# A change to a kernel

A Trainium2 kernel in Tile for eight cores. Each change is traced through the code before it is run; then its result is given, and at the end why.

## The inputs

From the reference program:

~~~python
kernel_name = 'mk_macaron_d2_jaxref_r8_5faf2a'
~~~

The reference program's inputs, by name, type and shape, before any split over the cores:

~~~text
L0_attn_x: bfloat16 [4, 512, 128]
L0_attn_W_DQ: bfloat16 [128, 32]
L0_attn_W_UQ: bfloat16 [32, 128]
L0_attn_W_QR: bfloat16 [32, 64]
L0_attn_W_DKV: bfloat16 [128, 32]
L0_attn_W_UK: bfloat16 [32, 128]
L0_attn_W_UV: bfloat16 [32, 128]
L0_attn_W_KR: bfloat16 [128, 4]
L0_attn_W_O: bfloat16 [128, 128]
L0_ffn_router_w: bfloat16 [128, 8]
L0_ffn_expert_bias: bfloat16 [8]
L0_ffn_w1: bfloat16 [8, 128, 128]
L0_ffn_w2: bfloat16 [8, 128, 128]
L0_ffn_w3: bfloat16 [8, 128, 128]
L0_ffn_sw1: bfloat16 [128, 128]
L0_ffn_sw2: bfloat16 [128, 128]
L0_ffn_sw3: bfloat16 [128, 128]
L1_attn_gate_W: bfloat16 [1152, 128]
L1_attn_value_W: bfloat16 [128, 128]
L1_attn_gamma: bfloat16 [128]
L1_attn_beta: bfloat16 [128]
L1_ffn_W_in: bfloat16 [2040, 128]
L1_ffn_b_in: bfloat16 [2040]
L1_ffn_W_out: bfloat16 [128, 2040]
~~~

## The kernel

This version passes the check below. Parts that the changes do not touch are left out, as marked.

~~~python
import numpy as np
import ml_dtypes
import concourse.bass as bass
from concourse import mybir
F32 = mybir.dt.float32
BF16 = mybir.dt.bfloat16
I32 = mybir.dt.int32
ALU = mybir.AluOpType
ACTF = mybir.ActivationFunctionType
AX = mybir.AxisListType
GROUPS = [list(range(8))]
SHIFTS = (0, -32, -16, -4, -1, 1, 4, 16, 32)
BIG = float(2 ** 20)
SCALE = float(1.0 / np.sqrt(np.float32(12.0)))
HALO = 32
LIM = 76.0 ** 2
def input_shard_spec():
    return {"L0_attn_x": (("core_a", "core_b"), None, None)}
def _tables():
    inv = 10000.0 ** (-np.arange(0, 4, 2, dtype=np.float64) / 4)
    pos = np.arange(512, dtype=np.float64)
    ang = pos[:, None] * inv
# ... lines 23 to 32 left out
    blk = lambda t, k: t[:, 128 * k:128 * (k + 1)]
    rope = []
    for order in ((3, 0, 2, 1), (2, 1, 0, 0)):
        q = np.concatenate([blk(tq, k) for k in order[:2]], 1)
        k_ = np.concatenate([blk(tk, k) for k in order], 1)
        rope.append(np.tile(np.concatenate([q, k_], 1), (4, 1)))
# ... lines 39 to 43 left out
    def anc(n):
        out = []
        while n > 0:
            p = (n - 1) // 2
            out.append((p, (n - 1) % 2))
            n = p
        return out
    for n in range(255):
        dst, col = (pa, n) if n < 127 else (pb, n - 127)
# ... lines 53 to 56 left out
        dst[127, col] = -BIG * ones
# ... lines 58 to 64 left out
    sel = np.stack([np.tile([1.0, 0.0], (128, 1)), np.tile([0.0, 1.0], (128, 1))])
    keep = np.tril(np.ones((128, 128)))
    one, nil = np.ones((128, 128)), np.zeros((128, 128))
    masks = []
    for lay in (((keep, one, one, one), (nil, keep, nil, nil)), ((keep, one, nil, one), (nil, keep, one, nil))):
        masks.append(np.concatenate([np.concatenate(r, 1) for r in lay], 1))
    amask = (np.stack(masks) - 1.0) * 1e30
    return const, rope, sel, amask
def kernel(tc, ins, outs):
# ... lines 74 to 81 left out
    pid = nc.partition_id()
    hid = pid % 2
    V, A, G, PE = nc.vector, nc.scalar, nc.gpsimd, nc.tensor
    def nosync(later, earlier):
        tc.add_manual_dep(
            later.ins, earlier.ins.name,
            mybir.DependencyInfo(mybir.DependencyClass.NoSync, mybir.DependencyReason.DATA),
            reason="psum group order",
        )
# ... lines 91 to 95 left out
    ):
        def wt(shape, dt, name):
            return wp.tile(shape, dt, name=name)
        def bank(shape, dt, name):
            return bp.tile(shape, dt, name=name, tag="bk")
        def st(shape, dt, name, bufs=4):
            return sp.tile(shape, dt, name=name, tag=name.split("@")[0], bufs=bufs)
        wz = wt([128, 512], BF16, "wz")
# ... lines 104 to 113 left out
        ident = const[:, 0:128]
        halfI = const[:, 128:256]
# ... lines 116 to 120 left out
        rw = wt([128, 8], BF16, "rw")
        nc.sync.dma_start(out=rw[:], in_=ins["L0_ffn_router_w"][:, :])
        eb = wt([128, 8], BF16, "eb")
# ... lines 124 to 126 left out
        def wload(t, n, e0):
            nc.sync.dma_start(out=t[:, e0:e0 + 4, :], in_=ins["L0_ffn_w" + n][e0:e0 + 4, :, :].rearrange("e d h -> d e h"))
# ... lines 129 to 135 left out
        wkr = wt([128, 4], BF16, "wkr")
        wuq = wt([32, 128], BF16, "wuq")
# ... lines 138 to 154 left out
        brow = wt([16, 128], BF16, "brow")
        bin_d = ins["L1_ffn_b_in"][:]
        for c, off in ((0, 0), (1, 127)):
# ... lines 158 to 170 left out
        gw = wt([128, 9, 128], BF16, "gw")
        nc.sync.dma_start(out=gw[:], in_=ins["L1_attn_gate_W"][:, :].rearrange("(n e) d -> e n d", n=9))
        vw = wt([128, 128], BF16, "vw")
# ... lines 174 to 178 left out
        rwh = wt([128, 8], BF16, "rwh")
        A.mul(rwh[:], rw[:], 0.5)
        hF = [wt([128, 128], BF16, "hF%d" % i) for i in range(4)]
        for i in range(4):
            V.memset(hF[i][96:128, :], 1.0)
        wuqp = wt([32, 16, 32], BF16, "wuqp")
        V.memset(wuqp[:], 0.0)
        wk = wt([128, 16, 32], BF16, "wk")
# ... lines 187 to 191 left out
        n_warm = [0]
        def warm(n, after=None):
            ps = bank([128, 512], F32, "warm%d" % n_warm[0])
            n_warm[0] += 1
            for _ in range(n):
                m = PE.matmul(ps[:], lhsT=wz[:, 0:128], rhs=wz[:], start=True, stop=True)
                if after is not None:
                    nosync(m, after)
        warm(8)
        last = {}
        def ln_stats(x, name):
            s6 = st([128, 6], F32, "s6@" + name)
            mv = st([128, 2], F32, "mv@" + name)
            rs = st([128, 1], F32, "rs@" + name)
            V.bn_stats(s6[:], x)
            V.bn_aggr(mv[:], s6[:])
            V.tensor_scalar(rs[:], mv[:, 1:2], 1e-5, None, op0=ALU.add)
            G.tensor_tensor(rs[:], rs[:], neghalf[:], op=ALU.pow)
            return mv, rs
        last = {}
        def dum(n, cols=256):
            ps = bank([128, 512], F32, "dum%d" % n_warm[0])
            n_warm[0] += 1
            for _ in range(n):
                PE.matmul(ps[:, 0:cols], lhsT=wz[:, 0:128], rhs=wz[:, 0:cols], start=True, stop=True)
        def ln_h(x, name, stats=None):
            mv, rs = stats or ln_stats(x, name)
            xm = st([128, 128], BF16, "xm@" + name)
            V.tensor_scalar(xm[:], x, mv[:, 0:1], None, op0=ALU.subtract)
            dg = st([128, 128], BF16, "dg@" + name)
            V.tensor_scalar(dg[:], ident, rs[:], None, op0=ALU.mult)
            return xm, dg
        def ln_t(xd, name, dst=None, rows=128):
            ps = bank([128, 128], F32, "hTp@" + name)
            PE.matmul(ps[0:rows, :], lhsT=xd[0][:, 0:rows], rhs=xd[1][:], start=True, stop=True)
            if dst is None:
                dst = st([128, 128], BF16, "hT@" + name)[:]
            last[name] = A.copy(dst[0:rows], ps[0:rows, :])
            return dst
        def ln_T(x, name, dst=None, prio=0, rows=128):
            with tc.high_priority(offset=prio):
                return ln_t(ln_h(x, name), name, dst, rows)
        def gating(hT, name):
            lg = bank([128, 8], F32, name + "_lg")
            PE.matmul(lg[:], lhsT=hT, rhs=rwh[:], start=True, stop=True)
            mx = st([128, 1], F32, "mx@" + name)
            V.tensor_reduce(mx[:], lg[:], axis=AX.X, op=ALU.max, negate=True)
            th = st([128, 8], F32, "th@" + name)
            A.activation(th[:], lg[:], ACTF.Tanh, bias=mx[:])
            om = st([128, 8], F32, "om@" + name)
            V.tensor_scalar(om[:], th[:], -1.0, 1.0, op0=ALU.mult, op1=ALU.add)
            V.reciprocal(om[:], om[:])
            ex = st([128, 8], F32, "ex@" + name)
            sm = st([128, 2], F32, "sm@" + name)
            V.scalar_tensor_tensor(ex[:], th[:], 1.0, om[:], op0=ALU.add, op1=ALU.mult, accum_out=sm[:, 0:1])
            tb = st([128, 8], F32, "tb@" + name)
            V.scalar_tensor_tensor(tb[:], eb[:], sm[:, 0:1], ex[:], op0=ALU.mult, op1=ALU.add)
            V.reciprocal(sm[:, 1:2], sm[:, 0:1])
            top = st([128, 8], F32, "top@" + name)
            V.max(top[:], tb[:])
            sc = st([128, 8], F32, "sc@" + name)
            V.tensor_scalar(sc[:], ex[:], sm[:, 1:2], None, op0=ALU.mult)
            wg = st([128, 8], BF16, "wg@" + name)
            V.scalar_tensor_tensor(wg[:], tb[:], top[:, 1:2], sc[:], op0=ALU.is_ge, op1=ALU.mult)
            return wg
        PEM = {mybir.EngineType.PE}
        def acc(t, name):
            return ap.tile([128, 512], F32, name=name, tag="acc%d" % t)
        def keep(a, n, cols=256):
            for _ in range(n):
                PE.matmul(a[:, 512 - cols:512], lhsT=wz[:, 0:128], rhs=wz[:, 0:cols], start=False, stop=False, skip_group_check=True)
        def moe_pair(xs, hT2, name, xos, ln, order, k=0):
            hts = [hT2[:, 128 * t:128 * t + 128] for t in range(2)]
            xd = [ln_h(xs[t], "%s%d" % (ln, t)) for t in range(2)]
            wgs = []
            for t in range(2):
                ln_t(xd[t], "%s%d" % (ln, t), hts[t])
                dum(2, 128)
            wgs.append(gating(hts[0], name + "g0"))
            y = [acc(t, "%s_y%d" % (name, t)) for t in range(2)]
            gg = {}
            def AB(t, e0):
                nm = "%s%d%d" % (name, t, e0)
                aps = bank([128, 4, 128], F32, nm + "a")
                bps = bank([128, 4, 128], F32, nm + "b")
                for j in range(4):
                    PE.matmul(aps[:, j, :], lhsT=w1[:, e0 + j, :], rhs=hts[t], start=True, stop=True)
                for j in range(4):
                    PE.matmul(bps[:, j, :], lhsT=w3[:, e0 + j, :], rhs=hts[t], start=True, stop=True)
                sa = st([128, 4, 128], BF16, "sa4@" + nm, 4)
                A.activation(sa[:], aps[:], ACTF.Silu)
                g = st([128, 4, 128], BF16, "gg4@" + nm, 4)
                V.tensor_tensor(g[:], sa[:], bps[:], op=ALU.mult)
                gg[t, e0] = g
            def E8():
                ab = bank([128, 2, 256], F32, name + "ab8")
                PE.matmul(ab[:, 0, :], lhsT=w1[:, 8, :], rhs=hT2[:, :], start=True, stop=True)
                PE.matmul(ab[:, 1, :], lhsT=w3[:, 8, :], rhs=hT2[:, :], start=True, stop=True)
                sa = st([128, 256], BF16, "sa8@" + name, 2)
                A.activation(sa[:], ab[:, 0, :], ACTF.Silu)
                g = st([128, 256], BF16, "gg8@" + name, 2)
                V.tensor_tensor(g[:], sa[:], ab[:, 1, :], op=ALU.mult)
                return g
            def RW(t, e0, E=V):
                nm = "%s%d%d" % (name, t, e0)
                rp = bank([128, 4, 128], F32, nm + "r")
                for j in range(4):
                    PE.matmul(rp[:, j, :], lhsT=wgs[t][:, e0 + j:e0 + j + 1].to_broadcast([128, 128]), rhs=ident, start=True, stop=True)
                R = st([128, 4, 128], BF16, "R@" + nm, 4)
                A.copy(R[:], rp[:])
                g = gg[t, e0]
                E.tensor_tensor(g[:], g[:], R[:], op=ALU.mult)
            def Y(t, e0):
                for j in range(4):
                    PE.matmul(y[t][:, 0:128], lhsT=gg[t, e0][:, j, :], rhs=w2[:, e0 + j, :], start=False, stop=(e0 == 4 and j == 3), skip_group_check=True)
            AB(0, 0)
            wgs.append(gating(hts[1], name + "g1"))
            AB(*order[0])
            AB(*order[1])
            RW(0, 0, G)
            RW(0, 4, G)
            AB(1, 4)
# ... lines 314 to 325 left out
            with tc.high_priority(offset=60):
                V.scalar_tensor_tensor(xos[1], y[1][:, 0:128], 0.5, xs[1], op0=ALU.mult, op1=ALU.add)
        def flat(a):
            return a.rearrange("p a d -> p (a d)")
        x0 = [flat(xall[:, bass.ds(3 - hid, 1), :]), flat(xall[:, bass.ds(hid, 1), :])]
        x1 = [wt([128, 128], F32, "x1_%d" % t) for t in range(2)]
# ... lines 332 to 334 left out
        G.tensor_copy(wuqp[:, :, 0:8], wuq[:].rearrange("p (h d) -> p h d", h=16))
        qr_v = wqr[:].rearrange("p (h i e) -> p h i e", h=16, i=2)
        for i in range(2):
            for a in range(2):
                base = 8 + 8 * i + 4 * a
                for r in range(2):
                    G.tensor_copy(wuqp[:, :, base + r:base + 4:2], qr_v[:, :, i, :])
        G.memset(brow[0:8, 127:128], 1.0)
        kr16 = wt([128, 2, 8], BF16, "kr16")
        for m in range(4):
            G.tensor_copy(kr16[:, :, 2 * m:2 * m + 2], wkr[:].rearrange("p (i e) -> p i e", i=2))
        G.tensor_copy(wk[:, :, 8:24], kr16[:].rearrange("p i c -> p (i c)").unsqueeze(1).to_broadcast([128, 16, 16]))
# ... lines 347 to 363 left out
        hT = wt([128, 256], BF16, "hTa")
        winT = wt([128, 2, 8, 128], BF16, "winT")
        woutT = wt([128, 2, 8, 128], BF16, "woutT")
        win2 = wt([128, 2, 8, 128], BF16, "win2")
        def wtr(kind, c, q, act=False):
            ps = bank([128, 4, 128], BF16, "wtr%s%d%d" % (kind, c, q))
            for p in range(4):
                o = 255 * (4 * q + p) + 127 * c
                PE.transpose(ps[:, p, :], win2[:, c, 4 * q + p, :] if kind == "i" else wout[:, o:o + 128], ident)
            (A.copy if act else V.tensor_copy)((winT if kind == "i" else woutT)[:, c, 4 * q:4 * q + 4], ps[:])
        def w2sub(c):
            for q in range(4):
                G.tensor_tensor(win2[:, c, 2 * q:2 * q + 2, 0:127], win[:, c, 2 * q:2 * q + 2, 0:127],
                                win[:, c, 2 * q:2 * q + 2, 127:128].to_broadcast([128, 2, 127]), op=ALU.subtract)
        w2sub(0)
# ... lines 379 to 381 left out
        QT = wt([128, 4, 256], BF16, "QT")
        QD = wt([128, 4, 128], BF16, "QD")
        KT = wt([128, 4, 256], BF16, "KT")
        KP = wt([128, 4, 256], BF16, "KP")
        hP = wt([128, 256], BF16, "hP")
        def proj(dst, col, w, src, tab, name):
            ps = bank([128, 4, 128], F32, name)
            for g in range(4):
                PE.matmul(ps[:, g, :], lhsT=w[:, 128 * g:128 * g + 128], rhs=src, start=True, stop=True)
            return V.tensor_tensor(dst[:, :, col:col + 128], ps[:], tab.unsqueeze(1).to_broadcast([128, 4, 128]), op=ALU.mult)
        def vproj(src, kb0, name):
            ps = bank([128, 2, 128], F32, name)
            for j in range(2):
                PE.matmul(ps[:, j, :], lhsT=src[:, 128 * j:128 * j + 128], rhs=wv[:], start=True, stop=True)
            V.tensor_copy(vext[:, kb0:kb0 + 2, :, 0:8], ps[:].rearrange("p j (h d) -> p j h d", h=16))
        o0t = acc(0, "oacc0")
        o0 = o0t[:, 0:144].rearrange("p (h c) -> p h c", h=16)
        o1 = ap.tile([128, 2, 16, 9], F32, name="oacc1", tag="acc1")
        def S(K, kc, Q, qc, half, name):
            pss = [bank([128, 4, 128], F32, name + "%d" % (2 * half + i)) for i in range(2)]
            for g in range(4):
                for i in range(2):
                    r = 2 * half + i
                    PE.matmul(pss[i][:, g, :],
                              lhsT=K[32 * r:32 * r + 32, g, kc:kc + 128],
                              rhs=Q[32 * r:32 * r + 32, g, qc:qc + 128], start=True, stop=True)
            pts = []
            for i in range(2):
                pt = st([128, 4, 128], BF16, "pt@" + name + "%d" % (2 * half + i), 10)
                e_ = A.activation(pt[:], pss[i][:], ACTF.Exp, scale=SCALE)
                if "exp" not in last:
                    nosync(e_, pl)
                last["exp"] = e_
                pts.append(pt)
            return pts
        def PV(pts, half, o, kb):
            for i in range(2):
                for g in range(4):
                    h = 4 * g + 2 * half + i
                    PE.matmul(o[:, h, :], lhsT=pts[i][:, g, :], rhs=vext[:, kb, h, :], start=False, stop=False, skip_group_check=True)
        sq = wt([128, 4, 768], BF16, "sq")
# ... lines 423 to 426 left out
        with tc.manual_schedule(engines={mybir.EngineType.PE, mybir.EngineType.DVE, mybir.EngineType.Pool}):
            def kp(t):
                proj(KT, 128 * t, wk_f, hT[:, 128 * t:128 * t + 128], rope[:, 256 + 128 * t:384 + 128 * t], "kp%d" % t)
            def qp(t):
                proj(QT, 128 * t, wq, hT[:, 128 * t:128 * t + 128], rope[:, 128 * t:128 * t + 128], "qp%d" % t)
            xd0 = ln_h(x1[0][:], "ln20")
            xd1 = ln_h(x1[1][:], "ln21")
            dum(2, 512)
# ... lines 435 to 440 left out
            with tc.collective(replica_groups=GROUPS, shared_outs=[e[:] for e in evs], sems=2) as cc:
                incs = [cc.remote_dma_broadcast_einops(evs[t][:], hT[:, 128 * t:128 * t + 128], remote_sem=cc.sems[t], repeat="R p f -> S p R f")
                        for t in range(2)]
                for t in range(2):
                    cc.wait_inc(cc.sems[t], incs[t], acquire=[evs[t][:]])
            pl = A.preload_act_table_set("exp_and_others")
            nosync(pl, last["ln21"])
            w2sub(1)
            def mask(pts):
                for pt in pts:
                    V.tensor_tensor(pt[:], pt[:], tri.unsqueeze(1).to_broadcast([128, 4, 128]), op=ALU.mult)
# ... lines 452 to 464 left out
            sh = (pid // 2) * 2 + 1 - hid
# ... lines 466 to 477 left out
            V.tensor_copy(hP[:, 128:256], es[:, 1, :])
            vproj(hP, 2, "vpp")
            for g in range(4):
                G.tensor_tensor(sq[:, g, 0:256], QT[:, g, :], QT[:, g, :], op=ALU.mult)
            for g in range(4):
                G.tensor_tensor(sq[:, g, 256:512], KT[:, g, :], KT[:, g, :], op=ALU.mult)
            mask(ss0)
            mask(ss1)
            d0 = S(KP, 0, QD, 0, 0, "aD")
# ... lines 487 to 489 left out
            V.tensor_tensor(sq[:, :, 512:768], KP[:], KP[:], op=ALU.mult)
# ... lines 491 to 496 left out
            lp0 = S(KP, 128, QT, 0, 0, "aLp")
            PV(d0, 0, o1[:, 1], 2)
# ... lines 499 to 504 left out
            lp1 = S(KP, 128, QT, 0, 1, "aLp")
            PV(d1, 1, o1[:, 1], 2)
# ... lines 507 to 509 left out
            PV(lp0, 0, o0, 3)
            PV(lp1, 1, o0, 3)
        flag = nc.values_load(cnt[0:1, 0:1], min_val=0, max_val=16)
# ... lines 513 to 564 left out
        x2 = wt([128, 2, 128], F32, "x2")
        gwT = wt([128, 9, 128], BF16, "gwT")
        vwT = wt([128, 128], BF16, "vwT")
        with tc.manual_schedule(engines={mybir.EngineType.PE, mybir.EngineType.Activation}):
# ... lines 569 to 576 left out
            for t in (1, 0):
                PE.matmul(pr[:, t, :], lhsT=oT[:, 128 * t:128 * t + 128], rhs=wo[:], start=True, stop=True)
            for t in (1, 0):
                slot = hid if t == 0 else 1 - hid
                V.tensor_tensor(flat(x2[:][:, bass.ds(slot, 1), :]), pr[:, t, :], x1[t][:], op=ALU.add)
# ... lines 582 to 593 left out
            dum(4, 512)
        with tc.manual_schedule(engines=PEM):
            moe_pair([x2[:, t, :] for t in range(2)], hT3, "m2", [x3[t][:] for t in range(2)], "ln3", ((0, 4), (1, 0)))
        def fff_pair(xs, name, hs, outs_, k0, stats=None):
            y = [acc(t, "%s_y%d" % (name, t)) for t in range(2)]
            hts, lg, act = {}, {}, {}
            def L(t, q, c):
                p = bank([128, 4, 128], F32, "%s%d%d%d" % (name, t, q, c))
                first = None
                for j in range(4):
                    m = PE.matmul(p[:, j, :], lhsT=winT[:, c, 4 * q + j, :], rhs=hts[t], start=(j == 0), stop=False, skip_group_check=True)
                    if first is None:
                        first = m
                    else:
                        nosync(m, first)
                lg[t, q, c] = p
            def D(t, q):
                dec = st([128, 4, 128], BF16, "dec@%s%d%d" % (name, t, q), 4)
                V.tensor_scalar(dec[:], lg[t, q, 0][:], 0.0, None, op0=ALU.is_gt)
                act[t, q] = st([128, 2, 4, 128], BF16, "act@%s%d%d" % (name, t, q), 4)
                return dec
            def P(t, q, c, dec):
                PE.matmul(lg[t, q, c][:], lhsT=(pathA, pathB)[c], rhs=dec[:], start=False, stop=True, skip_group_check=True)
                A.activation(act[t, q][:, c], lg[t, q, c][:], ACTF.Silu)
            def Y(t, q, c):
                for j in range(4):
                    PE.matmul(y[t][:, 0:128], lhsT=act[t, q][:, c, j, :], rhs=woutT[:, c, 4 * q + j, :],
                              start=(q == 0 and j == 0 and c == 0), stop=(q == 1 and j == 3 and c == 1), skip_group_check=True)
            def res(t):
                with tc.high_priority(offset=60):
                    V.scalar_tensor_tensor(outs_[t], y[t][:, 0:128], 0.5, xs[t], op0=ALU.mult, op1=ALU.add)
# ... lines 625 to 665 left out
        x4 = [wt([128, 128], F32, "x4_%d" % t) for t in range(2)]
        with tc.manual_schedule(engines=PEM):
            fff_pair([x3[t][:] for t in range(2)], "f1", hF[0:2], [x4[t][:] for t in range(2)], 7)
        for q in (1,):
# ... lines 670 to 672 left out
            V.tensor_copy(gwT[:, 4:8], ps[:])
        ps = bank([128, 2, 128], BF16, "gvTp")
        PE.transpose(ps[:, 0, :], gw[:, 8, :], ident)
        PE.transpose(ps[:, 1, :], vw[:], ident)
        V.tensor_copy(gwT[:, 8, :], ps[:, 0, :])
        V.tensor_copy(vwT[:], ps[:, 1, :])
        vx = wt([128, 256 + 2 * HALO], BF16, "vx")
        edge = wt([128, 2 * HALO], BF16, "edge")
        edges = wt([128, 8, 2 * HALO], BF16, "edges")
        ORDER = (1, 2, 3, 4, 5, 6, 7, 8)
        hts = []
        for t in range(2):
            hT = ln_T(x4[t][:], "ln5%d" % t, prio=150)
# ... lines 686 to 688 left out
            src = vps[:, 0:HALO] if t == 0 else vps[:, 128 - HALO:128]
            V.tensor_copy(edge[:, HALO * t:HALO * t + HALO], src)
            V.tensor_copy(vx[:, HALO + 128 * t:HALO + 128 * t + 128], vps[:])
        with tc.collective(replica_groups=GROUPS, shared_outs=[edges[:]], sems=1) as cc:
            (recv,) = cc.sems
            inc = cc.remote_dma_broadcast_einops(edges[:], edge[:], remote_sem=recv, repeat="R p f -> S p R f")
            cc.wait_inc(recv, inc, acquire=[edges[:]])
        ths = []
        xb4 = []
        for t in range(2):
            th = wt([128, 9, 128], BF16, "gth%d" % t)
            ths.append(th)
            for q in range(2):
                gp = bank([128, 4, 128], F32, "gp%d%d" % (t, q))
                for j in range(4):
                    PE.matmul(gp[:, j, :], lhsT=gwT[:, ORDER[4 * q + j], :], rhs=hts[t], start=True, stop=True)
                A.activation(th[:, 4 * q:4 * q + 4, :], gp[:], ACTF.Tanh, scale=0.5)
            gp = bank([128, 128], F32, "gp%d2" % t)
            PE.matmul(gp[:], lhsT=gwT[:, 0, :], rhs=hts[t], start=True, stop=True)
# ... lines 708 to 711 left out
        ex_ = edges[:, bass.ds((pid // 2) * 2 + 1 - hid, 1), :].rearrange("p a f -> p (a f)")
        V.tensor_copy(vx[:, 0:HALO], ex_[:, HALO:2 * HALO])
        V.tensor_copy(vx[:, HALO + 256:2 * HALO + 256], ex_[:, 0:HALO])
        x5 = [wt([128, 128], F32, "x5_%d" % t) for t in range(2)]
        o = [acc(t, "go%d" % t) for t in range(2)]
        pgs = [wt([128, 9, 128], BF16, "pg%d" % t) for t in range(2)]
        base = [HALO, HALO + 128]
        def vsum(t, ns, first=False):
            for n in ns:
                c0 = base[t] + SHIFTS[n]
                PE.matmul(o[t][:, 0:128], lhsT=vx[:, c0:c0 + 128], rhs=halfI, start=(first and n == ns[0]), stop=False, skip_group_check=True)
        def prod(t, n0):
            v0 = vx[:, base[t] + SHIFTS[n0]:base[t] + SHIFTS[n0] + 128]
            v2 = bass.AP(tensor=v0.tensor, offset=v0.offset, ap=[list(v0.ap[0]), [SHIFTS[n0 + 1] - SHIFTS[n0], 2], [1, 128]])
            V.tensor_tensor(pgs[t][:, n0 - 1:n0 + 1, :], ths[t][:, n0 - 1:n0 + 1, :], v2, op=ALU.mult)
        def psum(t, slots, last_=False):
            for i in slots:
                PE.matmul(o[t][:, 0:128], lhsT=pgs[t][:, i, :], rhs=halfI, start=False, stop=(last_ and i == slots[-1]), skip_group_check=True)
        near = ((0, 5, 6, 7, 8), (0, 1, 2, 3, 4))
        far = ((1, 2, 3, 4), (5, 6, 7, 8))
        with tc.manual_schedule(engines=PEM):
            for t in range(2):
                vsum(t, near[t], True)
                V.tensor_tensor(pgs[t][:, 8, :], ths[t][:, 8, :], vx[:, base[t]:base[t] + 128], op=ALU.mult)
                for n in near[t][1::2]:
                    prod(t, n)
                psum(t, (8,) + tuple(n - 1 for n in near[t][1:]))
            keep(o[0], 4)
            for t in range(2):
                vsum(t, far[t])
                for n in far[t][0::2]:
                    prod(t, n)
                psum(t, tuple(n - 1 for n in far[t]), True)
        with tc.manual_schedule(engines={mybir.EngineType.DVE}):
            def sx(x, nm_):
                s6 = st([128, 6], F32, "s6@" + nm_)
                V.bn_stats(s6[:], x)
                return s6
            def ag(s6, nm_):
                mv = st([128, 2], F32, "mv@" + nm_)
                V.bn_aggr(mv[:], s6[:])
                return mv
            def rsq(mv, nm_):
                rs = st([128, 1], F32, "rs@" + nm_)
                V.tensor_scalar(rs[:], mv[:, 1:2], 1e-5, None, op0=ALU.add)
                G.tensor_tensor(rs[:], rs[:], neghalf[:], op=ALU.pow)
                return rs
            us = [st([128, 128], F32, "u@%d" % t, 2) for t in range(2)]
            def mku(t, mv):
                V.scalar_tensor_tensor(us[t][:], o[t][:, 0:128], mv[:, 0:1], gam[:], op0=ALU.subtract, op1=ALU.mult)
            def mkx(t, rs):
                V.scalar_tensor_tensor(x5[t][:], us[t][:], rs[:], xb4[t][:], op0=ALU.mult, op1=ALU.add)
            def mkm(t, mv):
                xm = st([128, 128], BF16, "xm@f2n%d" % t)
                V.tensor_scalar(xm[:], x5[t][:], mv[:, 0:1], None, op0=ALU.subtract)
                return xm
            def mkd(t, rs):
                dg = st([128, 128], BF16, "dg@f2n%d" % t)
                V.tensor_scalar(dg[:], ident, rs[:], None, op0=ALU.mult)
                return dg
            a0 = sx(o[0][:, 0:128], "lng0")
            m0 = ag(a0, "lng0")
            a1 = sx(o[1][:, 0:128], "lng1")
            r0 = rsq(m0, "lng0")
            m1_ = ag(a1, "lng1")
            mku(0, m0)
            r1 = rsq(m1_, "lng1")
            mku(1, m1_)
            mkx(0, r0)
            a0 = sx(x5[0][:], "f2n0")
            f0 = ag(a0, "f2n0")
            r0 = rsq(f0, "f2n0")
            mkx(1, r1)
            a1 = sx(x5[1][:], "f2n1")
            xm0 = mkm(0, f0)
            f1_ = ag(a1, "f2n1")
            dg0 = mkd(0, r0)
            r1 = rsq(f1_, "f2n1")
            xm1 = mkm(1, f1_)
            dg1 = mkd(1, r1)
        blocks = ((3, 1), (0, 2))
        ress = [wt([128, 128], BF16, "res%d" % t) for t in range(2)]
        with tc.manual_schedule(engines=PEM):
            fff_pair([x5[t][:] for t in range(2)], "f2", hF[2:4], [ress[t][:] for t in range(2)], 12, ((xm0, dg0), (xm1, dg1)))
        ov = out[:, :, :].rearrange("b (k q e) d -> k q b (e d)", k=4, e=2)
        allr = [wt([64, 8, 2, 128], BF16, "allr%d" % t) for t in range(2)]
        with tc.collective(replica_groups=GROUPS, shared_outs=[a[:] for a in allr], sems=2) as cc:
            incs = [cc.remote_dma_broadcast_einops(allr[t][:], ress[t][:], remote_sem=cc.sems[t], repeat="R (q e) f -> S q R e f", sizes={"e": 2})
                    for t in range(2)]
            for t in range(2):
                cc.wait_inc(cc.sems[t], incs[t], acquire=[allr[t][:]])
        for t in range(2):
            rv = allr[t][:].rearrange("q (b h) e f -> q h b (e f)", h=2)
            for h in range(2):
                (nc.sync if h == 0 else nc.scalar).dma_start(out=ov[blocks[t][h]], in_=rv[:, h])
~~~

## The check

Each version is built for the chip and then run in the instruction-level simulator with its race detector on. The run must end, and the outputs must be finite and agree with the reference within bounds. A version can fail by a data race, a semaphore race, a deadlock, NaN or inf, wrong values, a read of memory that it has not written, or a refusal by the build. The simulator fills memory that was never written with NaN and refuses most reads of bytes that still belong to an earlier tile. Tile gives a tile its slot at its first write; tiles of one tag take their slots in the order in which the code first writes them, while other ready work may be reordered; a deadlock over slots is found when the kernel is built.

## Change 1, to the kernel above

~~~diff
--- before.py
+++ after.py
@@ -231,29 +231,31 @@
         def ln_T(x, name, dst=None, prio=0, rows=128):
             with tc.high_priority(offset=prio):
                 return ln_t(ln_h(x, name), name, dst, rows)
-        def gating(hT, name):
-            lg = bank([128, 8], F32, name + "_lg")
-            PE.matmul(lg[:], lhsT=hT, rhs=rwh[:], start=True, stop=True)
-            mx = st([128, 1], F32, "mx@" + name)
-            V.tensor_reduce(mx[:], lg[:], axis=AX.X, op=ALU.max, negate=True)
-            th = st([128, 8], F32, "th@" + name)
-            A.activation(th[:], lg[:], ACTF.Tanh, bias=mx[:])
-            om = st([128, 8], F32, "om@" + name)
+        def gating(lgp, name):
+            mx = st([128, 2], F32, "mx@" + name)
+            V.tensor_reduce(mx[:], lgp[:], axis=AX.X, op=ALU.max, negate=True)
+            th = st([128, 2, 8], F32, "th@" + name)
+            for t in range(2):
+                A.activation(th[:, t, :], lgp[:, t, :], ACTF.Tanh, bias=mx[:, t:t + 1])
+            om = st([128, 2, 8], F32, "om@" + name)
             V.tensor_scalar(om[:], th[:], -1.0, 1.0, op0=ALU.mult, op1=ALU.add)
             V.reciprocal(om[:], om[:])
-            ex = st([128, 8], F32, "ex@" + name)
-            sm = st([128, 2], F32, "sm@" + name)
-            V.scalar_tensor_tensor(ex[:], th[:], 1.0, om[:], op0=ALU.add, op1=ALU.mult, accum_out=sm[:, 0:1])
-            tb = st([128, 8], F32, "tb@" + name)
-            V.scalar_tensor_tensor(tb[:], eb[:], sm[:, 0:1], ex[:], op0=ALU.mult, op1=ALU.add)
-            V.reciprocal(sm[:, 1:2], sm[:, 0:1])
-            top = st([128, 8], F32, "top@" + name)
-            V.max(top[:], tb[:])
-            sc = st([128, 8], F32, "sc@" + name)
-            V.tensor_scalar(sc[:], ex[:], sm[:, 1:2], None, op0=ALU.mult)
-            wg = st([128, 8], BF16, "wg@" + name)
-            V.scalar_tensor_tensor(wg[:], tb[:], top[:, 1:2], sc[:], op0=ALU.is_ge, op1=ALU.mult)
-            return wg
+            ex = st([128, 2, 8], F32, "ex@" + name)
+            V.scalar_tensor_tensor(ex[:], th[:], 1.0, om[:], op0=ALU.add, op1=ALU.mult)
+            sm = st([128, 2, 1], F32, "sm@" + name)
+            V.tensor_reduce(sm[:, :, 0], ex[:], axis=AX.X, op=ALU.add)
+            V.reciprocal(sm[:], sm[:])
+            sc = st([128, 2, 8], F32, "sc@" + name)
+            V.tensor_tensor(sc[:], ex[:], sm[:].to_broadcast([128, 2, 8]), op=ALU.mult)
+            tb = st([128, 2, 8], F32, "tb@" + name)
+            V.tensor_tensor(tb[:], sc[:], eb[:].unsqueeze(1).to_broadcast([128, 2, 8]), op=ALU.add)
+            top = st([128, 2, 8], F32, "top@" + name)
+            wg = st([128, 2, 8], BF16, "wg@" + name)
+            for t in range(2):
+                V.max(top[:, t, :], tb[:, t, :])
+            for t in range(2):
+                V.scalar_tensor_tensor(wg[:, t, :], tb[:, t, :], top[:, t, 1:2], sc[:, t, :], op0=ALU.is_ge, op1=ALU.mult)
+            return [wg[:, t, :] for t in range(2)]
         PEM = {mybir.EngineType.PE}
         def acc(t, name):
             return ap.tile([128, 512], F32, name=name, tag="acc%d" % t)
@@ -264,10 +266,11 @@
             hts = [hT2[:, 128 * t:128 * t + 128] for t in range(2)]
             xd = [ln_h(xs[t], "%s%d" % (ln, t)) for t in range(2)]
             wgs = []
+            lgp = bank([128, 2, 8], F32, name + "_lg")
             for t in range(2):
                 ln_t(xd[t], "%s%d" % (ln, t), hts[t])
                 dum(2, 128)
-            wgs.append(gating(hts[0], name + "g0"))
+            PE.matmul(lgp[:, 0, :], lhsT=hts[0], rhs=rwh[:], start=True, stop=True)
             y = [acc(t, "%s_y%d" % (name, t)) for t in range(2)]
             gg = {}
             def AB(t, e0):
@@ -300,17 +303,22 @@
                 R = st([128, 4, 128], BF16, "R@" + nm, 4)
                 A.copy(R[:], rp[:])
                 g = gg[t, e0]
-                E.tensor_tensor(g[:], g[:], R[:], op=ALU.mult)
+                return E.tensor_tensor(g[:], g[:], R[:], op=ALU.mult)
             def Y(t, e0):
                 for j in range(4):
                     PE.matmul(y[t][:, 0:128], lhsT=gg[t, e0][:, j, :], rhs=w2[:, e0 + j, :], start=False, stop=(e0 == 4 and j == 3), skip_group_check=True)
             AB(0, 0)
-            wgs.append(gating(hts[1], name + "g1"))
+            PE.matmul(lgp[:, 1, :], lhsT=hts[1], rhs=rwh[:], start=True, stop=True)
+            with tc.high_priority(offset=60):
+                wgs.extend(gating(lgp, name))
             AB(*order[0])
             AB(*order[1])
+            if name == "m1":
+                AB(1, 4)
             RW(0, 0, G)
-            RW(0, 4, G)
-            AB(1, 4)
+            last["rw"] = RW(0, 4, G)
+            if name != "m1":
+                AB(1, 4)
             g8 = E8()
             RW(1, 0)
             RW(1, 4)
@@ -332,18 +340,16 @@
         hT1 = wt([128, 256], BF16, "hT1")
         with tc.manual_schedule(engines=PEM):
             moe_pair(x0, hT1, "m1", [x1[t][:] for t in range(2)], "ln1", ((1, 0), (0, 4)))
-        G.tensor_copy(wuqp[:, :, 0:8], wuq[:].rearrange("p (h d) -> p h d", h=16))
+        nosync(G.tensor_copy(wuqp[:, :, 0:8], wuq[:].rearrange("p (h d) -> p h d", h=16)), last["rw"])
         qr_v = wqr[:].rearrange("p (h i e) -> p h i e", h=16, i=2)
+        wq_v = wuqp[:, :, 8:24].rearrange("p h (i a e r) -> p h i a e r", i=2, a=2, e=2)
         for i in range(2):
-            for a in range(2):
-                base = 8 + 8 * i + 4 * a
-                for r in range(2):
-                    G.tensor_copy(wuqp[:, :, base + r:base + 4:2], qr_v[:, :, i, :])
-        G.memset(brow[0:8, 127:128], 1.0)
-        kr16 = wt([128, 2, 8], BF16, "kr16")
-        for m in range(4):
-            G.tensor_copy(kr16[:, :, 2 * m:2 * m + 2], wkr[:].rearrange("p (i e) -> p i e", i=2))
-        G.tensor_copy(wk[:, :, 8:24], kr16[:].rearrange("p i c -> p (i c)").unsqueeze(1).to_broadcast([128, 16, 16]))
+            for r in range(2):
+                nosync(G.tensor_copy(wq_v[:, :, i, :, :, r], qr_v[:, :, i, :].unsqueeze(2).to_broadcast([32, 16, 2, 2])), last["rw"])
+        kr16 = wt([128, 2, 4, 2], BF16, "kr16")
+        nosync(G.tensor_copy(kr16[:], wkr[:].rearrange("p (i e) -> p i e", i=2).unsqueeze(2).to_broadcast([128, 2, 4, 2])), last["rw"])
+        G.tensor_copy(wk[:, :, 8:24], kr16[:].rearrange("p i m e -> p (i m e)").unsqueeze(1).to_broadcast([128, 16, 16]))
+        nosync(G.memset(brow[0:8, 127:128], 1.0), last["rw"])
         wdT_ps = bank([32, 2, 128], BF16, "wdT_ps")
         PE.transpose(wdT_ps[:, 0, :], wdq[:], ident)
         PE.transpose(wdT_ps[:, 1, :], wdkv[:], ident)
@@ -375,7 +381,6 @@
             for q in range(4):
                 G.tensor_tensor(win2[:, c, 2 * q:2 * q + 2, 0:127], win[:, c, 2 * q:2 * q + 2, 0:127],
                                 win[:, c, 2 * q:2 * q + 2, 127:128].to_broadcast([128, 2, 127]), op=ALU.subtract)
-        w2sub(0)
         for c in range(2):
             for q in range(2):
                 wtr("o", c, q, True)
@@ -431,7 +436,7 @@
                 proj(QT, 128 * t, wq, hT[:, 128 * t:128 * t + 128], rope[:, 128 * t:128 * t + 128], "qp%d" % t)
             xd0 = ln_h(x1[0][:], "ln20")
             xd1 = ln_h(x1[1][:], "ln21")
-            dum(2, 512)
+            dum(2, 128)
             ln_t(xd0, "ln20", hT[:, 0:128])
             dum(1, 256)
             kp(0)
@@ -445,7 +450,6 @@
                     cc.wait_inc(cc.sems[t], incs[t], acquire=[evs[t][:]])
             pl = A.preload_act_table_set("exp_and_others")
             nosync(pl, last["ln21"])
-            w2sub(1)
             def mask(pts):
                 for pt in pts:
                     V.tensor_tensor(pt[:], pt[:], tri.unsqueeze(1).to_broadcast([128, 4, 128]), op=ALU.mult)
@@ -462,6 +466,8 @@
             mask(ll1)
             ls1 = S(KT, 128, QT, 0, 1, "aLs")
             PV(ll1, 1, o0, 0)
+            for g in range(4):
+                G.tensor_tensor(sq[:, g, 0:256], QT[:, g, :], QT[:, g, :], op=ALU.mult)
             sh = (pid // 2) * 2 + 1 - hid
             ev = [e[:, bass.ds(sh, 1), :].rearrange("p a f -> p (a f)") for e in evs]
             es = wt([128, 2, 128], BF16, "es")
@@ -475,40 +481,41 @@
             PV(ls0, 0, o0, 1)
             ss1 = S(KT, 128, QT, 128, 1, "ass")
             PV(ls1, 1, o0, 1)
+            for g in range(4):
+                G.tensor_tensor(sq[:, g, 256:512], KT[:, g, :], KT[:, g, :], op=ALU.mult)
+            w2sub(0)
+            w2sub(1)
+            d0 = S(KP, 0, QD, 0, 0, "aD")
+            mask(ss0)
+            mask(ss1)
             V.tensor_copy(hP[:, 128:256], es[:, 1, :])
             vproj(hP, 2, "vpp")
-            for g in range(4):
-                G.tensor_tensor(sq[:, g, 0:256], QT[:, g, :], QT[:, g, :], op=ALU.mult)
-            for g in range(4):
-                G.tensor_tensor(sq[:, g, 256:512], KT[:, g, :], KT[:, g, :], op=ALU.mult)
-            mask(ss0)
-            mask(ss1)
-            d0 = S(KP, 0, QD, 0, 0, "aD")
+            V.tensor_tensor(sq[:, :, 512:768], KP[:], KP[:], op=ALU.mult)
             PV(ss0, 0, o1[:, 0], 1)
             d1 = S(KP, 0, QD, 0, 1, "aD")
             PV(ss1, 1, o1[:, 0], 1)
-            V.tensor_tensor(sq[:, :, 512:768], KP[:], KP[:], op=ALU.mult)
+            lp0 = S(KP, 128, QT, 0, 0, "aLp")
+            PV(d0, 0, o1[:, 1], 2)
             nps = bank([128, 6, 4, 4], F32, "nps")
             for k in range(6):
                 for g in range(4):
                     PE.matmul(nps[:, k, g, :], lhsT=sq[:, g, 128 * k:128 * k + 128], rhs=bo, start=True, stop=True)
             V.tensor_reduce(nm[:, 0, :], nps[:, 0:2].rearrange("p k g r -> p (g r) k"), axis=AX.X, op=ALU.max)
             V.tensor_reduce(nm[:, 1, :], nps[:, 2:6].rearrange("p k g r -> p (g r) k"), axis=AX.X, op=ALU.max)
-            lp0 = S(KP, 128, QT, 0, 0, "aLp")
-            PV(d0, 0, o1[:, 1], 2)
+            lp1 = S(KP, 128, QT, 0, 1, "aLp")
+            PV(d1, 1, o1[:, 1], 2)
             nT = bank([16, 2, 128], BF16, "nT")
             for k in range(2):
                 PE.transpose(nT[:, k, :], nm[:, k, :], ident)
             V.tensor_reduce(hm[:], nT[:], axis=AX.X, op=ALU.max)
             V.tensor_tensor(hm[:, 0:1], hm[:, 0:1], hm[:, 1:2], op=ALU.mult)
             V.tensor_scalar(okf[:], hm[:, 0:1], LIM, None, op0=ALU.is_le)
-            lp1 = S(KP, 128, QT, 0, 1, "aLp")
-            PV(d1, 1, o1[:, 1], 2)
+            PV(lp0, 0, o0, 3)
             cps = bank([1, 1], F32, "cps")
             PE.matmul(cps[:], lhsT=okf[:], rhs=onec[0:16, :], start=True, stop=True)
             V.tensor_copy(cnt[:], cps[:])
-            PV(lp0, 0, o0, 3)
             PV(lp1, 1, o0, 3)
+            dum(3, 512)
         flag = nc.values_load(cnt[0:1, 0:1], min_val=0, max_val=16)
         on = wt([128, 2, 128], BF16, "on")
         osb = [st([128, 16, 9], F32, "osb@%d" % t, 2) for t in range(2)]
@@ -574,11 +581,15 @@
                 if t == 1:
                     nosync(A.preload_act_table_set("silu_and_others"), tp_)
             V.tensor_copy(oT[:], oT_ps[:].rearrange("p t c -> p (t c)"))
+            dum(1, 512)
             for t in (1, 0):
                 PE.matmul(pr[:, t, :], lhsT=oT[:, 128 * t:128 * t + 128], rhs=wo[:], start=True, stop=True)
+            dum(2, 256)
             for t in (1, 0):
-                slot = hid if t == 0 else 1 - hid
-                V.tensor_tensor(flat(x2[:][:, bass.ds(slot, 1), :]), pr[:, t, :], x1[t][:], op=ALU.add)
+                for u_ in range(2):
+                    slot = hid if t == u_ else 1 - hid
+                    r_ = slice(64 * u_, 64 * u_ + 64)
+                    V.tensor_tensor(flat(x2[:][r_, bass.ds(slot, 1), :]), pr[r_, t, :], x1[t][r_, :], op=ALU.add)
             bps_ = bank([128, 16], BF16, "bT_ps")
             PE.transpose(bps_[:], brow[:], ident[0:16, 0:16])
             A.copy(win2[:, :, :, 127], bps_[:].rearrange("p (c k) -> p c k", c=2))
@@ -591,7 +602,6 @@
             A.copy(gwT[:, 0:4], ps[:])
             x3 = [wt([128, 128], F32, "x3_%d" % t) for t in range(2)]
             hT3 = wt([128, 256], BF16, "hT3")
-            dum(4, 512)
         with tc.manual_schedule(engines=PEM):
             moe_pair([x2[:, t, :] for t in range(2)], hT3, "m2", [x3[t][:] for t in range(2)], "ln3", ((0, 4), (1, 0)))
         def fff_pair(xs, name, hs, outs_, k0, stats=None):
@@ -665,83 +675,99 @@
             res(1)
         x4 = [wt([128, 128], F32, "x4_%d" % t) for t in range(2)]
         with tc.manual_schedule(engines=PEM):
-            fff_pair([x3[t][:] for t in range(2)], "f1", hF[0:2], [x4[t][:] for t in range(2)], 7)
-        for q in (1,):
             ps = bank([128, 4, 128], BF16, "gwTp1")
             for n in range(4):
                 PE.transpose(ps[:, n, :], gw[:, 4 + n, :], ident)
-            V.tensor_copy(gwT[:, 4:8], ps[:])
-        ps = bank([128, 2, 128], BF16, "gvTp")
-        PE.transpose(ps[:, 0, :], gw[:, 8, :], ident)
-        PE.transpose(ps[:, 1, :], vw[:], ident)
-        V.tensor_copy(gwT[:, 8, :], ps[:, 0, :])
-        V.tensor_copy(vwT[:], ps[:, 1, :])
+            A.copy(gwT[:, 4:8], ps[:])
+            ps = bank([128, 2, 128], BF16, "gvTp")
+            PE.transpose(ps[:, 0, :], gw[:, 8, :], ident)
+            PE.transpose(ps[:, 1, :], vw[:], ident)
+            A.copy(gwT[:, 8, :], ps[:, 0, :])
+            A.copy(vwT[:], ps[:, 1, :])
+            fff_pair([x3[t][:] for t in range(2)], "f1", hF[0:2], [x4[t][:] for t in range(2)], 5)
         vx = wt([128, 256 + 2 * HALO], BF16, "vx")
         edge = wt([128, 2 * HALO], BF16, "edge")
         edges = wt([128, 8, 2 * HALO], BF16, "edges")
         ORDER = (1, 2, 3, 4, 5, 6, 7, 8)
+        ths = []
+        xb4 = []
+        x5 = [wt([128, 128], F32, "x5_%d" % t) for t in range(2)]
+        o = [acc(t, "go%d" % t) for t in range(2)]
+        pgs = [wt([128, 9, 128], BF16, "pg%d" % t) for t in range(2)]
+        base = [HALO, HALO + 128]
+        hop = [192, -64]
+        def vtok(t, s_):
+            v0 = vx[:, base[t] + s_:base[t] + s_ + 64]
+            return bass.AP(tensor=v0.tensor, offset=v0.offset, ap=[list(v0.ap[0]), [hop[t], 2], [1, 64]])
+        def vsum(t):
+            for n in range(9):
+                PE.matmul(o[t][:, 0:128], lhsT=vtok(t, SHIFTS[n]), rhs=halfI, start=(n == 0), stop=False, skip_group_check=True)
+        def prod(t, n0):
+            v0 = vx[:, base[t] + SHIFTS[n0]:base[t] + SHIFTS[n0] + 64]
+            v2 = bass.AP(tensor=v0.tensor, offset=v0.offset, ap=[list(v0.ap[0]), [SHIFTS[n0 + 1] - SHIFTS[n0], 2], [hop[t], 2], [1, 64]])
+            sl = slice(n0 - 1, n0 + 1)
+            V.tensor_tensor(pgs[t][:, sl, :].rearrange("p s (c k) -> p s c k", c=2),
+                            ths[t][:, sl, :].rearrange("p s (c k) -> p s c k", c=2), v2, op=ALU.mult)
+        def psum(t, slots, last_=False):
+            for i in slots:
+                PE.matmul(o[t][:, 0:128], lhsT=pgs[t][:, i, :], rhs=halfI, start=False, stop=(last_ and i == slots[-1]), skip_group_check=True)
+        def two(a):
+            return a.rearrange("p (c k) -> p c k", c=2)
         hts = []
-        for t in range(2):
-            hT = ln_T(x4[t][:], "ln5%d" % t, prio=150)
+        def front(t):
+            xd = ln_h(x4[t][:], "ln5%d" % t)
+            hT = ln_t(xd, "ln5%d" % t)
             hts.append(hT)
             vps = bank([128, 128], F32, "vps%d" % t)
             PE.matmul(vps[:], lhsT=vwT[:], rhs=hT, start=True, stop=True)
-            src = vps[:, 0:HALO] if t == 0 else vps[:, 128 - HALO:128]
-            V.tensor_copy(edge[:, HALO * t:HALO * t + HALO], src)
-            V.tensor_copy(vx[:, HALO + 128 * t:HALO + 128 * t + 128], vps[:])
-        with tc.collective(replica_groups=GROUPS, shared_outs=[edges[:]], sems=1) as cc:
-            (recv,) = cc.sems
-            inc = cc.remote_dma_broadcast_einops(edges[:], edge[:], remote_sem=recv, repeat="R p f -> S p R f")
-            cc.wait_inc(recv, inc, acquire=[edges[:]])
-        ths = []
-        xb4 = []
-        for t in range(2):
+            if t == 0:
+                V.tensor_copy(edge[:, 0:HALO], vps[:, 0:HALO])
+                V.tensor_copy(edge[:, HALO:2 * HALO], vps[:, 128 - HALO:128])
+            V.tensor_copy(vtok(t, 0), two(vps[:]))
+        def gates(t):
+            hT = hts[t]
             th = wt([128, 9, 128], BF16, "gth%d" % t)
             ths.append(th)
             for q in range(2):
                 gp = bank([128, 4, 128], F32, "gp%d%d" % (t, q))
                 for j in range(4):
-                    PE.matmul(gp[:, j, :], lhsT=gwT[:, ORDER[4 * q + j], :], rhs=hts[t], start=True, stop=True)
+                    PE.matmul(gp[:, j, :], lhsT=gwT[:, ORDER[4 * q + j], :], rhs=hT, start=True, stop=True)
                 A.activation(th[:, 4 * q:4 * q + 4, :], gp[:], ACTF.Tanh, scale=0.5)
             gp = bank([128, 128], F32, "gp%d2" % t)
-            PE.matmul(gp[:], lhsT=gwT[:, 0, :], rhs=hts[t], start=True, stop=True)
+            PE.matmul(gp[:], lhsT=gwT[:, 0, :], rhs=hT, start=True, stop=True)
             A.activation(th[:, 8, :], gp[:], ACTF.Tanh, scale=0.5)
             xb = wt([128, 128], F32, "xb4_%d" % t)
             G.tensor_tensor(xb[:], x4[t][:], bet[:], op=ALU.add)
             xb4.append(xb)
-        ex_ = edges[:, bass.ds((pid // 2) * 2 + 1 - hid, 1), :].rearrange("p a f -> p (a f)")
-        V.tensor_copy(vx[:, 0:HALO], ex_[:, HALO:2 * HALO])
-        V.tensor_copy(vx[:, HALO + 256:2 * HALO + 256], ex_[:, 0:HALO])
-        x5 = [wt([128, 128], F32, "x5_%d" % t) for t in range(2)]
-        o = [acc(t, "go%d" % t) for t in range(2)]
-        pgs = [wt([128, 9, 128], BF16, "pg%d" % t) for t in range(2)]
-        base = [HALO, HALO + 128]
-        def vsum(t, ns, first=False):
-            for n in ns:
-                c0 = base[t] + SHIFTS[n]
-                PE.matmul(o[t][:, 0:128], lhsT=vx[:, c0:c0 + 128], rhs=halfI, start=(first and n == ns[0]), stop=False, skip_group_check=True)
-        def prod(t, n0):
-            v0 = vx[:, base[t] + SHIFTS[n0]:base[t] + SHIFTS[n0] + 128]
-            v2 = bass.AP(tensor=v0.tensor, offset=v0.offset, ap=[list(v0.ap[0]), [SHIFTS[n0 + 1] - SHIFTS[n0], 2], [1, 128]])
-            V.tensor_tensor(pgs[t][:, n0 - 1:n0 + 1, :], ths[t][:, n0 - 1:n0 + 1, :], v2, op=ALU.mult)
-        def psum(t, slots, last_=False):
-            for i in slots:
-                PE.matmul(o[t][:, 0:128], lhsT=pgs[t][:, i, :], rhs=halfI, start=False, stop=(last_ and i == slots[-1]), skip_group_check=True)
-        near = ((0, 5, 6, 7, 8), (0, 1, 2, 3, 4))
-        far = ((1, 2, 3, 4), (5, 6, 7, 8))
+        def mid(t):
+            V.tensor_tensor(two(pgs[t][:, 8, :]), two(ths[t][:, 8, :]), vtok(t, 0), op=ALU.mult)
         with tc.manual_schedule(engines=PEM):
-            for t in range(2):
-                vsum(t, near[t], True)
-                V.tensor_tensor(pgs[t][:, 8, :], ths[t][:, 8, :], vx[:, base[t]:base[t] + 128], op=ALU.mult)
-                for n in near[t][1::2]:
-                    prod(t, n)
-                psum(t, (8,) + tuple(n - 1 for n in near[t][1:]))
-            keep(o[0], 4)
-            for t in range(2):
-                vsum(t, far[t])
-                for n in far[t][0::2]:
-                    prod(t, n)
-                psum(t, tuple(n - 1 for n in far[t]), True)
+            dum(1, 512)
+            with tc.high_priority(offset=150):
+                front(0)
+            with tc.collective(replica_groups=GROUPS, shared_outs=[edges[:]], sems=1) as cc:
+                (recv,) = cc.sems
+                inc = cc.remote_dma_broadcast_einops(edges[:], edge[:], remote_sem=recv, repeat="R p f -> S p R f")
+                cc.wait_inc(recv, inc, acquire=[edges[:]])
+            gates(0)
+            with tc.high_priority(offset=150):
+                front(1)
+            gates(1)
+            vsum(1)
+            for n in (1, 3, 5, 7):
+                prod(1, n)
+            mid(1)
+            mid(0)
+            psum(1, tuple(range(9)), True)
+            ex_ = edges[:, bass.ds((pid // 2) * 2 + 1 - hid, 1), :].rearrange("p a f -> p (a f)")
+            V.tensor_copy(vx[:, 0:HALO], ex_[:, HALO:2 * HALO])
+            V.tensor_copy(vx[:, HALO + 256:2 * HALO + 256], ex_[:, 0:HALO])
+            dum(2, 256)
+            vsum(0)
+            for n in (1, 3, 5, 7):
+                prod(0, n)
+            psum(0, (8, 0, 1, 2, 3, 4, 5, 6, 7), True)
+            dum(8, 512)
         with tc.manual_schedule(engines={mybir.EngineType.DVE}):
             def sx(x, nm_):
                 s6 = st([128, 6], F32, "s6@" + nm_)
@@ -769,38 +795,41 @@
                 dg = st([128, 128], BF16, "dg@f2n%d" % t)
                 V.tensor_scalar(dg[:], ident, rs[:], None, op0=ALU.mult)
                 return dg
+            a1 = sx(o[1][:, 0:128], "lng1")
+            m1_ = ag(a1, "lng1")
             a0 = sx(o[0][:, 0:128], "lng0")
+            r1 = rsq(m1_, "lng1")
             m0 = ag(a0, "lng0")
-            a1 = sx(o[1][:, 0:128], "lng1")
+            mku(1, m1_)
             r0 = rsq(m0, "lng0")
-            m1_ = ag(a1, "lng1")
-            mku(0, m0)
-            r1 = rsq(m1_, "lng1")
-            mku(1, m1_)
-            mkx(0, r0)
-            a0 = sx(x5[0][:], "f2n0")
-            f0 = ag(a0, "f2n0")
-            r0 = rsq(f0, "f2n0")
             mkx(1, r1)
             a1 = sx(x5[1][:], "f2n1")
+            mku(0, m0)
+            f1_ = ag(a1, "f2n1")
+            mkx(0, r0)
+            r1 = rsq(f1_, "f2n1")
+            a0 = sx(x5[0][:], "f2n0")
+            xm1 = mkm(1, f1_)
+            f0 = ag(a0, "f2n0")
+            dg1 = mkd(1, r1)
+            r0 = rsq(f0, "f2n0")
             xm0 = mkm(0, f0)
-            f1_ = ag(a1, "f2n1")
             dg0 = mkd(0, r0)
-            r1 = rsq(f1_, "f2n1")
-            xm1 = mkm(1, f1_)
-            dg1 = mkd(1, r1)
-        blocks = ((3, 1), (0, 2))
         ress = [wt([128, 128], BF16, "res%d" % t) for t in range(2)]
         with tc.manual_schedule(engines=PEM):
-            fff_pair([x5[t][:] for t in range(2)], "f2", hF[2:4], [ress[t][:] for t in range(2)], 12, ((xm0, dg0), (xm1, dg1)))
-        ov = out[:, :, :].rearrange("b (k q e) d -> k q b (e d)", k=4, e=2)
+            fff_pair([x5[t][:] for t in (1, 0)], "f2", hF[2:4], [ress[t][:] for t in (1, 0)], 0, ((xm1, dg1), (xm0, dg0)))
+        blk = ((3, -2), (0, 2))
         allr = [wt([64, 8, 2, 128], BF16, "allr%d" % t) for t in range(2)]
         with tc.collective(replica_groups=GROUPS, shared_outs=[a[:] for a in allr], sems=2) as cc:
-            incs = [cc.remote_dma_broadcast_einops(allr[t][:], ress[t][:], remote_sem=cc.sems[t], repeat="R (q e) f -> S q R e f", sizes={"e": 2})
-                    for t in range(2)]
-            for t in range(2):
+            incs = {t: cc.remote_dma_broadcast_einops(allr[t][:], ress[t][:], remote_sem=cc.sems[t], repeat="R (q e) f -> S q R e f", sizes={"e": 2})
+                    for t in (1, 0)}
+            for t in (1, 0):
                 cc.wait_inc(cc.sems[t], incs[t], acquire=[allr[t][:]])
-        for t in range(2):
-            rv = allr[t][:].rearrange("q (b h) e f -> q h b (e f)", h=2)
-            for h in range(2):
-                (nc.sync if h == 0 else nc.scalar).dma_start(out=ov[blocks[t][h]], in_=rv[:, h])
+        for t in (1, 0):
+            for u_ in range(2):
+                b0, bs = blk[u_ if t == 0 else 1 - u_]
+                src = allr[t][32 * u_:32 * u_ + 32].rearrange("q (b h) e f -> q h b (e f)", h=2)
+                o0_ = out[:, :, :]
+                dst = bass.AP(tensor=o0_.tensor, offset=o0_.offset + (b0 * 128 + 64 * u_) * 128,
+                              ap=[[256, 32], [bs * 16384, 2], [65536, 4], [1, 256]])
+                (nc.sync if u_ == 0 else nc.scalar).dma_start(out=dst, in_=src)
~~~

### Trace

1. The diff, hunk by hunk.
   - `gating` handles both token tiles at once; its `[128,8]` `st` tiles become `[128,2,8]`, and `lgp` is one `bk` bank written at columns 0:8 and 8:16.
   - In `moe_pair`, the two router matmuls are split around `AB(0, 0)`, `AB(1, 4)` moves for m1, and `last["rw"]` is stored.
   - The Pool copies into `wuqp` and `kr16` are merged and ordered after `last["rw"]`.
   - `w2sub(0)` and `w2sub(1)`, the `sq` products, `d0`, `lp0`, `lp1` and the PVs move; some `dum` calls change.
   - `x2` is filled by 64-row halves.
   - The gwT and vwT transposes move before f1; `k0` changes.
   - The gate phase uses `vtok` with `hop = [192, -64]`; `edge` comes from t=0 alone, and tile 1 runs before the halo.
   - The normalization order, the f2 order and the output DMAs are changed.

2. Does the second `start=True` in the bank of `lgp` spoil the first logits? The flag clears bits over the bank, and the Trainium skill's PSUM page says that the data stay. Nothing accumulates in `lgp`, so columns 0:8 survive until the reduce, which follows both matmuls.

3. Is the new routing the same function? The old test compared `eb*sum + ex`; the new one compares `ex/sum + eb`. That is the old test divided by a positive sum, so the ranking is kept. `sm[:, :, 0]` receives `[128,2]` from a `[128,2,8]` reduce in F32. `V.max` still sees 8 values per call. The returned `wg[:, t, :]` is `[128,8]`, and `RW` slices one column of it. Lines 314 to 325 of `moe_pair` are left out and may also use `wgs`.

4. Can the bank order in `moe_pair` lock? The first writes are hTp, dum, hTp, dum, `lgp`, aps, bps. Only `lgp` stays open across `AB(0, 0)`; its second matmul needs no new slot. The readers of aps and bps do not wait on routing. `gg4` has four slots for four live tiles in either order. No cycle appears.

5. Are the merged Pool copies equal? The old column was `8 + 8i + 4a + r + 2e`. In `(i a e r)` with sizes 2,2,2,2 the new column is 8 + 8i + 4a + 2e + r, with source `qr_v[:, :, i, e]`: identical. The largest is 8+8+4+2+1 = 23. `kr16` at `(i, m, e)` has flat index 8i+2m+e, as before. The nosync edges join Pool to Pool and point to an earlier instruction, so they close no loop.

6. Who needs `win2` early? The old and new first reader is `wtr("i", ...)`, which transposes all 128 columns including 127. Column 127 is written by `A.copy(win2[:, :, :, 127], ...)` after the attention, so the reads follow both moved `w2sub` calls.

7. Does the earlier `sq[:, g, 0:256]` read written `QT`? It needs `qp(0)` and `qp(1)`. `ls1` just before it needs `kp(1)` and `qp(0)`; the call of `qp(1)` is in left-out lines, so this rests on an unseen line. `sq[:, g, 256:512]` reads `KT`, whose halves `ls1` and the `ll` scores already use.

8. Can the moved scores lock? Between the old `hP[:, 128:256]` copy and the old `d0` no `proj` call and no write of `QD` is printed, so `KP` and `QD` were complete before. `pt` has 10 slots. With two per `S`, `d0` takes numbers 13 and 14, reusing 3 and 4; `lp1` takes 19 and 20, reusing 9 and 10 (`ss0`). `PV(ss0)` precedes `lp1` on PE, and the PVs for the reused tiles precede the others. DVE masks wait for exps, which wait for scores and for their `pt` slots. `vproj` precedes `PV(d0, 0, o1[:, 1], 2)`. `nps` follows every `sq` write.

9. Which tokens does `x2` now hold? For hid=0, t=0 is block 3 and t=1 is block 0. Rows 0:64 give slot 0 = 3a, slot 1 = 0a; rows 64:128 give slot 0 = 0b, slot 1 = 3b. For hid=1, slot 0 = (1a, 2b) and slot 1 = (2a, 1b). Each half covers both slots, so all of `x2` is written. Operands start at partition 0 or 64 throughout, and only `pr` is PSUM.

10. Does `vx` place them rightly? The sequence for hid=0 is 3a 3b 0a 0b at columns 32, 96, 160, 224. `vtok(0, 0)` starts at 32 and hops to 224: 3a, 0b. `vtok(1, 0)` starts at 160 and hops to 96: 0a, 3b. These match the rows. With shifts, t=1 spans 96-32 = 64 to 160+32+63 = 255, inside 32..287, so no halo is read. For t=0 the span is 0 to 224+32+63 = 319, the last column of 320. `edge` takes the first 32 of 3a and the last 32 of 0b, the true ends; the halo copies swap the partner's ends as before.

11. Is every gate slot ready? `prod` for n=1,3,5,7 fills slots 0..7 and `mid` fills slot 8, before `psum(1, ...)` and `psum(0, ...)`. Both `front` calls precede `vsum(1)`, and the halo copies precede `vsum(0)`. `vsum` opens its bank with `start=(n == 0)`. The negative hop is an element step in the free dimension, partition step untouched; `prod` has three free dimensions. The matching views of `pgs` and `ths` are `[128,2,2,64]`.

12. Are the normalization names crossed? `mkx(1, r1)` and `mkx(0, r0)` each run before `r1` and `r0` are rebound to the f2n values. `us` has two slots for two tiles. f2 receives x5, ress and (xm, dg) all in order 1, 0. Its `acc0` waits for `mku(0, m0)`, which needs nothing from f2. `k0=0` enters left-out lines of `fff_pair`.

13. Do the output DMAs land? q 0..31 are rows 0..63 of a slot. t=0,u=0 uses (3,-2): h=0 to block 3, h=1 to block 1, first halves. t=0,u=1 uses (0,2): 0b, 2b. t=1,u=0: 0a, 2a. t=1,u=1: 3b, 1b. These equal step 9. Strides: 256 for two rows, 16384 per block, 65536 per batch. The four regions are disjoint and stay inside each 65536. The pattern has four dimensions and one step of -32768; the Trainium skill does not say whether that is refused. Source and destination shapes are both 32, 2, 4, 256. For semaphores, `incs[t]` is paired with `cc.sems[t]` in both loops.

14. The forecast is a pass. The riskiest new access is `vtok(1, ...)` with its backward hop, closed by `hop = [192, -64]` agreeing with the `r_` split of `x2` and with columns 64 to 255. What remains is a refusal of the four-dimensional or negative-step DMA, and the unseen place of `qp(1)`; no printed line shows either to fail.

Verdict before the run: it passes the check (chance of passing: 66 in 100).

### Result

The version was refused by the build.

~~~text
AssertionError: matmul: the stationary operand (lhsT) lowers to [[320, 128], [-64, 2], [1, 64]], which must be a [K, M] pattern with exactly one free dimension (got 3 dims including the partition dim); slice or rearrange lhsT so its free dims merge (the compiler back end: "RHS AP can only have one free dimension")
~~~

## Trying a fix

The message names the stationary operand of a matmul as `[[320, 128], [-64, 2], [1, 64]]`. The 320 is the row of `vx` (256 + 2 * HALO), and -64 is `hop[1]`, so the call is `vsum(1)`, whose `lhsT=vtok(t, SHIFTS[n])` has two free dimensions. Runs of 64 columns lie 64 apart backwards and cannot merge. `vsum(0)`, with hop 192, has the same fault. The Vector uses of `vtok` and `prod` are not under this rule, and `psum` loads contiguous 128-column blocks. A repair has to give each matmul one run. Two matmuls of 64 columns do so: rows 0:64 of `o[t]` take the first run, rows 64:128 the second. This keeps the token order, the arithmetic and the `vx` layout, without another copy or tile.

~~~diff
--- before.py
+++ after.py
@@ -702,5 +702,7 @@
         def vsum(t):
             for n in range(9):
-                PE.matmul(o[t][:, 0:128], lhsT=vtok(t, SHIFTS[n]), rhs=halfI, start=(n == 0), stop=False, skip_group_check=True)
+                for u_ in range(2):
+                    c0 = base[t] + SHIFTS[n] + hop[t] * u_
+                    PE.matmul(o[t][64 * u_:64 * u_ + 64, 0:128], lhsT=vx[:, c0:c0 + 64], rhs=halfI, start=(n == 0), stop=False, skip_group_check=True)
         def prod(t, n0):
             v0 = vx[:, base[t] + SHIFTS[n0]:base[t] + SHIFTS[n0] + 64]
~~~

Each `lhsT` is now `[128, 64]` with one free dimension. Both halves carry `start=True` at n == 0; by the Trainium skill's PSUM page the clearing covers only the written quadrants, so the halves do not disturb each other, and `psum` then adds over all 128 rows. New risks are the output starting at partition 64 and its column tile. A refusal of the output DMA, traced later, may still be hidden. A pass is more likely than not. Chance of passing: 74 in 100.

The patched version was refused by the build.

~~~text
ValueError: Unable to balance aps with more than 3 dims for APs out and allr1_1810 with shapes [32, 2, 4, 256] and [32, 2, 4, 256]; aps [[256, 32], [-32768, 2], [65536, 4], [1, 256]] and [[2048, 32], [256, 2], [512, 4], [1, 256]]
Generated at kernel.py:837
ant_traceback:   File "test.py", line 546, in test_kernel
_ret = kernel(tc, ins, outs)
File "kernel.py", line 837, in kernel
(nc.sync if u_ == 0 else nc.scalar).dma_start(out=dst, in_=src)
I-1818: ACT DMACopy wait:S[DMAHW3_88]>=64 wait:S[DMAHOSTGEN1_88]>=32 wait:S[DMAHOSTGEN2_88]>=32 wait:S[collective_4_88]>=16 out=[sym_ap(out)] in=[sym_ap(allr1_1810)] queue=qActDynamicHW mode=Copy oob_is_err=True cce_op=AluOpType.bypass single_packet=False ant_dge_precooked=False  update:S[DMAHW3_88]+=16 layer=timed_kernel
~~~

### A second try, on top of the first

The run shows the first fault gone: the build passes `vsum` and now stops at an output DMA that it hid. That DMA, on `allr1` with `[-32768, 2]`, is the pass t=1, `u_` 1, where `blk[0]` is (3, -2). The source runs `[256, 2], [512, 4]`, which in the order b, h is one run of eight steps of 256. The destination steps -32768 and 65536, which form no such run, so four dimensions stay where three are allowed. The pass before, with (0, 2), can be one run of step 32768 if it is rewritten in the order b, h. t=0, `u_` 0 has the same fault. A repair must give each DMA at most three dimensions. One DMA per h does: rows, four batches, 256 elements, block b0 + bs * h, in one form for both signs.

~~~diff
--- before.py
+++ after.py
@@ -833,5 +833,6 @@
                 src = allr[t][32 * u_:32 * u_ + 32].rearrange("q (b h) e f -> q h b (e f)", h=2)
                 o0_ = out[:, :, :]
-                dst = bass.AP(tensor=o0_.tensor, offset=o0_.offset + (b0 * 128 + 64 * u_) * 128,
-                              ap=[[256, 32], [bs * 16384, 2], [65536, 4], [1, 256]])
-                (nc.sync if u_ == 0 else nc.scalar).dma_start(out=dst, in_=src)
+                for h in range(2):
+                    dst = bass.AP(tensor=o0_.tensor, offset=o0_.offset + ((b0 + bs * h) * 128 + 64 * u_) * 128,
+                                  ap=[[256, 32], [65536, 4], [1, 256]])
+                    (nc.sync if u_ == 0 else nc.scalar).dma_start(out=dst, in_=src[:, h])
~~~

Both sides now have shape 32, 4, 256, three dimensions as in the kernel before the change. The blocks are 3 and 1, or 0 and 2, so the eight DMAs write disjoint regions that together cover the output. They raise the count from four to eight, each waiting for its `allr` tile. What remains is the first simulation of this version: values, the 64-row column tiles and the detector are still untested. Chance of passing: 80 in 100.

The patched version passed the check.

The run confirms both patches together, in build and simulation; the second was not tested alone, and the patched version was not run on a chip. For the check the patch cures both faults: the tokens and blocks stay the same. It gives up single DMAs for the positive steps, so eight replace four. The limit of three dimensions applies after merging. Whether the passes with (0, 2), written with four, would be accepted is not shown; no printed run builds them past the refused pass.

## Why change 1 failed

The deciding rule for `vsum`, one free dimension for the stationary operand, comes from the first message. The replaced kernel met it with `vx[:, c0:c0 + 128]`, one contiguous run.

The second fault's rule comes from the second message: what is left of a DMA's two patterns after merging may have no more than three dimensions. The replaced kernel met it by indexing one h per transfer, `ov[blocks[t][h]]` from `rv[:, h]`.

On a chip. The build refuses this version, so no program exists and nothing reaches a chip.

The trace in hindsight. Steps 10 and 11 leave the first fault out; the false step is 14. Step 10 worked out which columns `vtok` names, and step 11 cleared the access with "The negative hop is an element step in the free dimension, partition step untouched". The same helper serves VectorE and the stationary operand of TensorE, and its legality there was never tested. Step 14 named this access as the riskiest, wrongly called it closed on coverage alone, and so listed only the output DMAs and the place of `qp(1)` as what remains.

Step 13 counted four dimensions and the step of -32768 but left open whether that is refused; step 14 then wrote "no printed line shows either to fail". The first try's run settled it once the matmul assertion was out of the way. Merging h with the batches, which serves the positive step only when written in the order b, h, was the test to make for each entry of `blk`. The patched version splits by h for both signs.

To carry over. When a change replaces a contiguous slice with a hand-built access pattern, check it separately for each instruction that takes it: a matmul's `lhsT`, outside the DoubleRow modes, must reduce to one free dimension, even where VectorE accepts the same pattern, and a DMA's two patterns must together merge to at most three dimensions, which a negative step can prevent.
